# A change to a kernel

A Trainium2 kernel in raw Bass. Each change is traced through the code before it is run; then its result is given, and at the end why.

## The inputs

From the reference program:

~~~python
kernel_name = 'mk_xattn_seq_d1_seqx_r2_07db13'
_drawn_inputs = setup_inputs
def setup_inputs(seed: int=0):
    np.random.seed(seed)
    _w = jnp.asarray
    def _rec_inputs():
        import jax
        import jax.numpy as jnp
        _rk = jax.random.key(seed)
        x = -7.109e-05 + 0.9999 * jax.random.normal(jax.random.fold_in(_rk, 1), (8, 224, 512), jnp.float32)
        _lenS = 224 - jax.random.randint(jax.random.fold_in(_rk, 7), (8,), 0, max(1, 224 // 4) + 1, jnp.int32)
        _lenS2 = 750 - jax.random.randint(jax.random.fold_in(_rk, 8), (8,), 0, max(1, 750 // 4) + 1, jnp.int32)
        _ctx_1024P = jax.random.normal(jax.random.fold_in(_rk, 11), (8, 16, 512), jnp.float32)
        _ctx_1024c = jax.random.dirichlet(jax.random.fold_in(_rk, 511), 0.3 * jnp.ones((16,), jnp.float32), (8, 750))
        _ctx_1024t = jnp.einsum('bsk,bkd->bsd', _ctx_1024c, _ctx_1024P)
        _ctx_1024t = _ctx_1024t * jax.lax.rsqrt(jnp.mean(jnp.square(_ctx_1024t)) + 1e-12) * 0.953939
        ctx_1024 = -5.72187e-05 + 0.999849 * (_ctx_1024t + 0.3 * jax.random.normal(jax.random.fold_in(_rk, 611), (8, 750, 512), jnp.float32))
        return (x, ctx_1024)
    x, ctx_1024 = _rec_inputs()
    def _L0_xattn_setup():
        import jax, jax.numpy as jnp
        import numpy as np
        TOPK = 10
        NUM_HEADS = 16
        key = jax.random.key(seed)
        ks = jax.random.split(key, 8)
        B, N, S, D = (32, 1024, 1024, 512)
        sc = 1.0 / np.sqrt(D)
        return {'base_hidden': jax.random.normal(ks[0], (B, N, D), jnp.float32), 'scaffold_hidden': jax.random.normal(ks[1], (B, S, D), jnp.float32), 'in_proj_w': jax.random.normal(ks[2], (3 * D, D), jnp.float32) * sc, 'in_proj_b': jax.random.normal(ks[3], (3 * D,), jnp.float32) * 0.02, 'out_w': jax.random.normal(ks[4], (D, D), jnp.float32) * sc, 'out_b': jax.random.normal(ks[5], (D,), jnp.float32) * 0.02, 'score_w': jax.random.normal(ks[6], (1, D), jnp.float32) * sc, 'score_b': jax.random.normal(ks[7], (1,), jnp.float32) * 0.02}
    _L0_xattn_all = _L0_xattn_setup()
    _L0_xattn_in = {k: v for k, v in _L0_xattn_all.items() if k in ('in_proj_w', 'in_proj_b', 'out_w', 'out_b', 'score_w', 'score_b')}
    del _L0_xattn_all
    return {'x': x, 'ctx_1024': ctx_1024, 'L0_xattn_in_proj_w': _L0_xattn_in['in_proj_w'], 'L0_xattn_in_proj_b': _L0_xattn_in['in_proj_b'], 'L0_xattn_out_w': _L0_xattn_in['out_w'], 'L0_xattn_out_b': _L0_xattn_in['out_b'], 'L0_xattn_score_w': _L0_xattn_in['score_w'], 'L0_xattn_score_b': _L0_xattn_in['score_b']}
def setup_inputs(seed=0):
    import zlib
    import numpy as np
    out = dict(_drawn_inputs(seed))
    spreads = {}
    factors = {'L0_xattn_in_proj_b': 8.0, 'L0_xattn_out_b': 8.0}
    for name, (base, spread) in spreads.items():
        noise = np.random.default_rng([zlib.crc32(name.encode()), seed]).standard_normal(out[name].shape)
        drawn = base * np.exp(spread * noise) if base else spread * noise
        out[name] = jnp.asarray(drawn.astype(out[name].dtype))
    for name, factor in factors.items():
        out[name] = (out[name] * factor).astype(out[name].dtype)
    return out
~~~

## The kernel

This version passes the check below.

~~~python
from contextlib import ExitStack
import concourse.bass as bass
from concourse import mybir
F32 = mybir.dt.float32
I32 = mybir.dt.int32
U32 = mybir.dt.uint32
ALU = mybir.AluOpType
ACT = mybir.ActivationFunctionType
AX = mybir.AxisListType
RMAX = bass.bass_isa.ReduceOp.max
B, N, D, S = 8, 224, 512, 750
HEADS, TOPK = 16, 10
DH = D // HEADS
P = 128
DT = D // P
HPT = P // DH
S_T = 6
S_P = S // S_T
BANK_T = S_T // 2
X_P = N // 2
HQ = HEADS * TOPK
GROUPS = [(0, 2), (2, B)]
GB = max(b1 - b0 for b0, b1 in GROUPS)
BQ = B * TOPK
SCALE = float(DH) ** -0.5
LOWEST = -3.4028234663852886e38
QK_STEPS = DT + 1
QK_UNITS = 2 * QK_STEPS
WARM_SCORES, WARM_CHOICE, WARM_GATHER = 11, 14, 18
CTX_MAIN = 120
def build(nc, x, ctx_rows, ctx_cols, wq, wk, wv, wo, in_bias, out_b, score_w, score_b, out):
    x_rows = x.rearrange("b n d -> (b n) d")
    out_rows = out.rearrange("b n d -> (b n) d")
    x_pairs = x.rearrange("b (p j) d -> p b j d", j=2)
    out_pairs = out.rearrange("b (p j) d -> p b j d", j=2)
    stack = ExitStack()
    with stack:
        def sb(name, shape, dt=F32):
            return stack.enter_context(nc.sbuf_tensor(name, shape, dt))
        def ps(name, shape):
            return stack.enter_context(nc.psum_tensor(name, shape, F32))
        def sem(name):
            return stack.enter_context(nc.semaphore(name))
        x_sb = sb("x_sb", [X_P, B, 2, D])
        wq_sb = sb("wq_sb", [P, DT, D])
        wk_sb = sb("wk_sb", [P, DT, D])
        wv_sb = sb("wv_sb", [P, DT, D])
        wo_sb = sb("wo_sb", [P, DT, D])
        bias_sb = sb("bias_sb", [P, 3, DT])
        out_b_sb = sb("out_b_sb", [BQ, D])
        score_w_sb = sb("score_w_sb", [X_P, D])
        score_b_sb = sb("score_b_sb", [GB, 1])
        ctx_c = [sb(f"ctx_c{n}", [P, DT, S_T, S_P]) for n in range(2)]
        ctx_r = [sb(f"ctx_r{n}", [S_P, S_T, D]) for n in range(2)]
        ident = sb("ident", [P, P])
        ones = sb("ones", [P, P])
        own_batch = sb("own_batch", [GB, GB, TOPK])
        row_base_i = sb("row_base_i", [GB, len(GROUPS)], I32)
        row_base = sb("row_base", [GB, len(GROUPS)])
        products = [sb(f"product{j}", [X_P, D]) for j in range(2)]
        scores = sb("scores", [X_P, 2, B])
        score_rows = sb("score_rows", [GB, N])
        score_rest = sb("score_rest", [GB, N])
        top = sb("top", [GB, 16])
        top_idx = sb("top_idx", [GB, 16], U32)
        idx_diag = sb("idx_diag", [GB, len(GROUPS), BQ])
        row_idx = [sb(f"row_idx{g}", [b1 * TOPK, 1], U32) for g, (b0, b1) in enumerate(GROUPS)]
        picked = [sb(f"picked{g}", [b1 * TOPK, D]) for g, (b0, b1) in enumerate(GROUPS)]
        picked_T = [sb(f"picked_T{g}", [P, DT, b1 * TOPK]) for g, (b0, b1) in enumerate(GROUPS)]
        key_bias = sb("key_bias", [P, DT, P])
        q_diag = [sb(f"q_diag{g}", [P, DT, b1 - b0, HPT, TOPK])
                  for g, (b0, b1) in enumerate(GROUPS)]
        qk = sb("qk", [P, B, QK_STEPS, HQ])
        col_max = sb("col_max", [S_P, HQ])
        all_max = sb("all_max", [S_P, HQ])
        shift = sb("shift", [S_P, HQ])
        probs = [sb(f"probs{n}", [S_P, S_T, HQ]) for n in range(2)]
        prob_sum = [sb(f"prob_sum{n}", [S_P, HQ]) for n in range(2)]
        inv_sum = sb("inv_sum", [P, HQ])
        mix = sb("mix", [P, DT, HEADS, BQ])
        o_T = sb("o_T", [P, DT, BQ])
        y_sb = sb("y_sb", [BQ, D])
        logits_ps = [ps(f"logits_ps{n}", [P, 2, 512]) for n in range(2)]
        mix_ps = [ps(f"mix_ps{n}", [P, 512]) for n in range(2)]
        misc_ps = [ps(f"misc_ps{n}", [P, 512]) for n in range(2)]
        heads_ps = [misc_ps[1][:, :], misc_ps[0][:, :], logits_ps[1][:, 0, :], logits_ps[1][:, 1, :]]
        fold_ps = mix_ps + misc_ps
        x_in = [sem(f"x_in{b}") for b in range(B)]
        score_w_in, score_b_in, bias_in, out_b_in = sem("score_w_in"), sem("score_b_in"), sem("bias_in"), sem("out_b_in")
        wq_in, wk_in, wv_in, wo_in = sem("wq_in"), sem("wk_in"), sem("wv_in"), sem("wo_in")
        ctx_c_in = [sem(f"ctx_c_in{n}") for n in range(2)]
        ctx_r_in = [sem(f"ctx_r_in{n}") for n in range(2)]
        consts_cleared, consts_done, vec_consts = sem("consts_cleared"), sem("consts_done"), sem("vec_consts")
        scored, scores_T, topk_step = sem("scored"), sem("scores_T"), sem("topk_step")
        idx_diag_done, idx_moved, idx_ready = sem("idx_diag_done"), sem("idx_moved"), sem("idx_ready")
        gathered = [sem(f"gathered{g}") for g in range(len(GROUPS))]
        picked_T_ps, picked_T_done = sem("picked_T_ps"), sem("picked_T_done")
        q_ps, q_done = sem("q_ps"), sem("q_done")
        qk_ps, qk_done = sem("qk_ps"), sem("qk_done")
        logits_done, max_done, max_step, shift_done = sem("logits_done"), sem("max_done"), sem("max_step"), sem("shift_done")
        shifted, exp_done, sum_done, den_done = sem("shifted"), sem("exp_done"), sem("sum_done"), sem("den_done")
        inv_done = sem("inv_done")
        mix_ready = [sem(f"mix_ready{n}") for n in range(2)]
        mix_out = [sem(f"mix_out{n}") for n in range(2)]
        o_ps, o_done, y_ps, y_done = sem("o_ps"), sem("o_done"), sem("y_ps"), sem("y_done")
        x_copied, scattered = sem("x_copied"), sem("scattered")
        block = stack.enter_context(nc.Block())
        @block.sync
        def _(sp):
            def load_cols(b, n):
                sp.dma_start(ctx_c[n][:, :, :, :], ctx_cols[b, :, :, :, :]).then_inc(ctx_c_in[n], 16)
            def load_rows(b, n):
                sp.dma_start(ctx_r[n][0:CTX_MAIN, :, :], ctx_rows[b, 0:CTX_MAIN, :, :]).then_inc(ctx_r_in[n], 16)
                sp.dma_start(ctx_r[n][CTX_MAIN:S_P, :, :], ctx_rows[b, CTX_MAIN:S_P, :, :]).then_inc(ctx_r_in[n], 16)
            def load_x(b0, b1):
                for b in range(b0, b1):
                    sp.dma_start(x_sb[:, b, :, :], x_pairs[:, b, :, :]).then_inc(x_in[b], 16)
            def copy_x(b):
                sp.dma_start(out_pairs[:, b, :, :], x_sb[:, b, :, :]).then_inc(x_copied, 16)
            load_x(*GROUPS[0])
            sp.dma_start(wq_sb[:, :, :], wq).then_inc(wq_in, 16)
            sp.dma_start(wk_sb[:, :, :], wk).then_inc(wk_in, 16)
            load_x(GROUPS[1][0], GROUPS[1][0] + 2)
            sp.wait_ge(gathered[0], 16)
            load_cols(0, 0)
            load_cols(1, 1)
            load_x(GROUPS[1][0] + 2, B)
            load_rows(0, 0)
            load_rows(1, 1)
            for b in range(B):
                sp.wait_ge(x_in[b], 16)
            with sp.Fori(0, B // 2 - 1) as i:
                for n in range(2):
                    b = i * 2 + (2 + n)
                    sp.wait_ge(logits_done, i * 2 + (1 + n))
                    load_cols(b, n)
                    sp.wait_ge(mix_ready[1], i * 2 + (1 + n))
                    load_rows(b, n)
                    copy_x(i * 2 + n)
            copy_x(B - 2)
            copy_x(B - 1)
            sp.dma_start(wv_sb[:, :, :], wv).then_inc(wv_in, 16)
            sp.dma_start(wo_sb[:, :, :], wo).then_inc(wo_in, 16)
            sp.wait_ge(scattered, 16)
        @block.gpsimd
        def _(pool):
            pool.memset(ident[:, :], 0.0).then_inc(consts_cleared, 1)
            pool.memset(own_batch[:, :, :], 0.0).then_inc(consts_cleared, 1)
            pool.memset(idx_diag[:, :, :], 0.0).then_inc(consts_done, 1)
            pool.wait_ge(consts_cleared, 2)
            pool.affine_select(out=ident[:, :], in_=ident[:, :], compare_op=ALU.not_equal, fill=1.0,
                               base=0, pattern=[[-1, P]], channel_multiplier=1).then_inc(consts_done, 1)
            pool.affine_select(out=own_batch[:, :, :], in_=own_batch[:, :, :], compare_op=ALU.not_equal, fill=1.0,
                               base=0, pattern=[[-1, GB], [0, TOPK]], channel_multiplier=1).then_inc(consts_done, 1)
            pool.iota(row_base_i[:, :], pattern=[[GROUPS[1][0] * N, len(GROUPS)]], base=0, channel_multiplier=N)\
                .then_inc(consts_done, 1)
            def gather(g):
                pool.wait_ge(idx_ready, g + 1)
                pool.indirect_dma_start(out=picked[g][:, :], out_offset=None, in_=x_rows,
                                        in_offset=bass.IndirectOffsetOnAxis(ap=row_idx[g][:, 0:1], axis=0))\
                    .then_inc(gathered[g], 16)
            gather(0)
            for b in range(B):
                if b in (GROUPS[0][0], GROUPS[1][0]):
                    pool.wait_ge(qk_done, QK_UNITS if b < GROUPS[1][0] else 2 * QK_UNITS)
                pool.wait_ge(max_done, b + 1)
                pool.wait_ge(shifted, b)
                pool.tensor_tensor(col_max[:, :], col_max[:, :], qk[0:S_P, b, DT, :], ALU.add).then_inc(max_step, 1)
                pool.wait_ge(max_step, b * 2 + 1)
                pool.partition_all_reduce(all_max[:, :], col_max[:, :], S_P, RMAX).then_inc(max_step, 1)
                pool.wait_ge(max_step, b * 2 + 2)
                pool.tensor_tensor(shift[:, :], qk[0:S_P, b, DT, :], all_max[:, :], ALU.subtract).then_inc(shift_done, 1)
                if b == 1:
                    gather(1)
            pool.wait_ge(x_copied, 16 * B)
            pool.wait_ge(y_done, 2)
            pool.indirect_dma_start(out=out_rows, out_offset=bass.IndirectOffsetOnAxis(ap=row_idx[1][:, 0:1], axis=0),
                                    in_=y_sb[:, :], in_offset=None).then_inc(scattered, 16)
        @block.scalar
        def _(act):
            act.dma_start(score_w_sb[:, :], score_w.broadcast_to([X_P, D])).then_inc(score_w_in, 16)
            act.dma_start(score_b_sb[:, :], score_b.broadcast_to([GB, 1])).then_inc(score_b_in, 16)
            act.dma_start(bias_sb[:, :, :], in_bias).then_inc(bias_in, 16)
            def copy_queries(g):
                b0, b1 = GROUPS[g]
                act.wait_ge(picked_T_ps, g + 1)
                nc.scalar.activation(picked_T[g][:, :, :], misc_ps[1][:, 0:DT * b1 * TOPK]
                                     .rearrange("p (t q) -> p t q", t=DT), ACT.Copy).then_inc(picked_T_done, 1)
                for u in range(QK_UNITS):
                    half, step = u // QK_STEPS, u % QK_STEPS
                    act.wait_ge(qk_ps, g * QK_UNITS + u + 1)
                    nc.scalar.activation(
                        qk[:, b0:b1, step, half * (HQ // 2):(half + 1) * (HQ // 2)].rearrange("p b (e c) -> p e b c", e=2),
                        fold_ps[u % 4][:, 0:HQ // 2 * (b1 - b0)].rearrange("p (e b c) -> p e b c", e=2, b=b1 - b0),
                        ACT.Copy).then_inc(qk_done, 1)
            def exponential(b, n):
                act.wait_ge(shifted, b + 1)
                nc.scalar.activation(probs[n][:, :, :], probs[n][:, :, :], ACT.Exp, scale=SCALE).then_inc(exp_done, 1)
            copy_queries(0)
            act.dma_start(out_b_sb[:, :], out_b.broadcast_to([BQ, D])).then_inc(out_b_in, 16)
            exponential(0, 0)
            exponential(1, 1)
            copy_queries(1)
            with act.Fori(1, B // 2) as i:
                exponential(i * 2, 0)
                exponential(i * 2 + 1, 1)
        @block.vector
        def _(dve):
            def score(b):
                dve.wait_ge(x_in[b], 16)
                for j in range(2):
                    if b:
                        dve.wait_ge(scored, 2 * b + j - 1)
                    nc.vector.tensor_tensor_reduce(
                        out=products[j][:, :], in0=x_sb[:, b, j, :], in1=score_w_sb[:, :], scale=1.0, scalar=0.0,
                        op0=ALU.mult, op1=ALU.add, accum_out=scores[:, j, b:b + 1]).then_inc(scored, 1)
            def link(ins, step):
                ins.then_inc(topk_step, 1)
                dve.wait_ge(topk_step, step)
            def choose_eight(g):
                nb = GROUPS[g][1] - GROUPS[g][0]
                dve.wait_ge(scores_T, g + 1)
                link(nc.vector.tensor_scalar(
                    score_rows[0:nb, :].rearrange("b (p j) -> b j p", j=2),
                    misc_ps[1][0:nb, 0:N].rearrange("b (j p) -> b j p", j=2), score_b_sb[0:nb, 0:1], None, ALU.add),
                    6 * g + 1)
                link(nc.vector.max(top[0:nb, 0:8], score_rows[0:nb, :]), 6 * g + 2)
                nc.vector.max_index(top_idx[0:nb, 0:8], top[0:nb, 0:8], score_rows[0:nb, :]).then_inc(topk_step, 1)
                nc.vector.match_replace(score_rest[0:nb, :], top[0:nb, 0:8], score_rows[0:nb, :], LOWEST)\
                    .then_inc(topk_step, 1)
            def choose_rest(g):
                b0, b1 = GROUPS[g]
                nb = b1 - b0
                dve.wait_ge(topk_step, 6 * g + 4)
                link(nc.vector.max(top[0:nb, 8:16], score_rest[0:nb, :]), 6 * g + 5)
                link(nc.vector.max_index(top_idx[0:nb, 8:16], top[0:nb, 8:16], score_rest[0:nb, :]), 6 * g + 6)
                nc.vector.scalar_tensor_tensor(
                    out=idx_diag[0:nb, g, b0 * TOPK:b1 * TOPK].rearrange("p (b q) -> p b q", q=TOPK),
                    in0=top_idx[0:nb, 0:TOPK].unsqueeze(1).broadcast_to([nb, nb, TOPK]),
                    scalar=row_base[0:nb, g:g + 1], in1=own_batch[0:nb, 0:nb, :], op0=ALU.add, op1=ALU.mult)\
                    .then_inc(idx_diag_done, 1)
            def move_idx(g):
                dve.wait_ge(idx_moved, g + 1)
                nc.vector.tensor_copy(row_idx[g][:, :], misc_ps[1][0:GROUPS[g][1] * TOPK, N:N + 1]).then_inc(idx_ready, 1)
            def spread_queries(g):
                b0, b1 = GROUPS[g]
                nb = b1 - b0
                for half in range(2):
                    dve.wait_ge(q_ps, 2 * g + half + 1)
                    for h in range(HPT):
                        rows = slice(h * DH, (h + 1) * DH)
                        last = nc.vector.tensor_tensor(
                            q_diag[g][rows, 2 * half:2 * half + 2, :, h, :],
                            misc_ps[half][rows, 0:2 * nb * TOPK].rearrange("p (t b q) -> p t b q", t=2, b=nb),
                            bias_sb[rows, 0, 2 * half:2 * half + 2].unsqueeze(2).unsqueeze(3)
                            .broadcast_to([DH, 2, nb, TOPK]), ALU.add)
                    last.then_inc(q_done, 1)
            def tiles(n):
                return logits_ps[n][0:S_P, :, 0:BANK_T * HQ].rearrange("p k (t c) -> p k t c", t=BANK_T)
            def find_max(b, n):
                dve.wait_ge(logits_done, b + 1)
                nc.vector.tensor_reduce(col_max[:, :], tiles(n).rearrange("p k t c -> p c k t"), AX.XY, ALU.max)\
                    .then_inc(max_done, 1)
            def subtract_max(b, n, waits_mix):
                dve.wait_ge(shift_done, b + 1)
                if waits_mix:
                    dve.wait_ge(mix_ready[1], b - 1)
                nc.vector.tensor_tensor(
                    probs[n][:, :, :].rearrange("p (k t) c -> p k t c", k=2), tiles(n),
                    shift[:, :].unsqueeze(1).unsqueeze(2).broadcast_to([S_P, 2, BANK_T, HQ]), ALU.add)\
                    .then_inc(shifted, 1)
            def sum_probs(b, n, waits_den):
                dve.wait_ge(exp_done, b + 1)
                if waits_den:
                    dve.wait_ge(den_done, b - 1)
                nc.vector.tensor_reduce(prob_sum[n][:, :], probs[n][:, :, :].rearrange("p t c -> p c t"), AX.X, ALU.add)\
                    .then_inc(sum_done, 1)
            def invert(b):
                dve.wait_ge(den_done, b + 1)
                if not isinstance(b, int) or b:
                    dve.wait_ge(mix_out[1], b)
                nc.vector.reciprocal(inv_sum[:, :], misc_ps[0][:, 0:HQ]).then_inc(inv_done, 1)
            def normalise(b, half):
                dve.wait_ge(inv_done, b + 1)
                dve.wait_ge(mix_ready[half], b + 1)
                nc.vector.tensor_tensor(
                    mix[:, 2 * half:2 * half + 2, :, bass.ds(b * TOPK, TOPK)],
                    mix_ps[half][:, 0:2 * HQ].rearrange("p (t h q) -> p t h q", t=2, h=HEADS),
                    inv_sum[:, :].rearrange("p (h q) -> p h q", h=HEADS).unsqueeze(1).broadcast_to([P, 2, HEADS, TOPK]),
                    ALU.mult).then_inc(mix_out[half], 1)
            def batch(b, n, waits=True):
                find_max(b, n)
                subtract_max(b, n, waits)
                invert(b - 1)
                normalise(b - 1, 0)
                normalise(b - 1, 1)
                sum_probs(b, n, waits)
            def finish_heads():
                for e in range(DT):
                    dve.wait_ge(o_ps, e + 1)
                    nc.vector.tensor_tensor(o_T[:, e, :], heads_ps[e][:, 0:BQ],
                                            bias_sb[:, 2, e:e + 1].broadcast_to([P, BQ]), ALU.add).then_inc(o_done, 1)
            def finish_output():
                dve.wait_ge(out_b_in, 16)
                for half in range(2):
                    cols = slice(half * (D // 2), (half + 1) * (D // 2))
                    dve.wait_ge(y_ps, half + 1)
                    nc.vector.tensor_tensor(y_sb[:, cols], logits_ps[0][0:BQ, half, 0:D // 2], out_b_sb[:, cols],
                                            ALU.add).then_inc(y_done, 1)
            for g in range(len(GROUPS)):
                nc.vector.memset(q_diag[g][:, :, :, :, :], 0.0).then_inc(vec_consts, 1)
            nc.vector.memset(ones[:, :], 1.0).then_inc(vec_consts, 1)
            dve.wait_ge(consts_done, 4)
            nc.vector.tensor_copy(row_base[:, :], row_base_i[:, :]).then_inc(vec_consts, 1)
            dve.wait_ge(vec_consts, 4)
            dve.wait_ge(score_w_in, 16)
            score(0)
            score(1)
            dve.wait_ge(score_b_in, 16)
            choose_eight(0)
            choose_rest(0)
            move_idx(0)
            dve.wait_ge(bias_in, 16)
            nc.vector.tensor_copy(key_bias[:, :, :], bias_sb[:, 1, :].unsqueeze(2).broadcast_to([P, DT, P]))\
                .then_inc(vec_consts, 1)
            spread_queries(0)
            score(2)
            score(3)
            score(4)
            score(5)
            find_max(0, 0)
            score(6)
            score(7)
            subtract_max(0, 0, False)
            choose_eight(1)
            find_max(1, 1)
            choose_rest(1)
            sum_probs(0, 0, False)
            move_idx(1)
            subtract_max(1, 1, False)
            invert(0)
            normalise(0, 0)
            sum_probs(1, 1, False)
            normalise(0, 1)
            invert(1)
            normalise(1, 0)
            normalise(1, 1)
            spread_queries(1)
            find_max(2, 0)
            subtract_max(2, 0, True)
            sum_probs(2, 0, True)
            with dve.Fori(1, B // 2 - 1) as i:
                batch(i * 2 + 1, 1)
                batch(i * 2 + 2, 0)
            batch(B - 1, 1)
            invert(B - 1)
            normalise(B - 1, 0)
            normalise(B - 1, 1)
            finish_heads()
            finish_output()
        @block.tensor
        def _(pe):
            def keep_warm(n):
                for _ in range(n):
                    nc.tensor.matmul(logits_ps[1][:, 1, 0:P], ones[:, :], ones[:, :], start=True, stop=True)
            def transpose_scores(g):
                b0, b1 = GROUPS[g]
                pe.wait_ge(scored, 2 * b1)
                if g:
                    pe.wait_ge(qk_done, QK_UNITS)
                for j in range(2):
                    last = nc.tensor.transpose(misc_ps[1][0:b1 - b0, j * X_P:(j + 1) * X_P],
                                               scores[:, j, b0:b1], ident[0:X_P, 0:X_P])
                last.then_inc(scores_T, 1)
            def move_idx(g):
                pe.wait_ge(idx_diag_done, g + 1)
                for k in range(g + 1):
                    b0, b1 = GROUPS[k]
                    last = nc.tensor.matmul(misc_ps[1][0:GROUPS[g][1] * TOPK, N:N + 1],
                                            idx_diag[0:b1 - b0, k, 0:GROUPS[g][1] * TOPK], ones[0:b1 - b0, 0:1],
                                            start=(k == 0), stop=(k == g))
                last.then_inc(idx_moved, 1)
            def transpose_picked(g):
                nq = GROUPS[g][1] * TOPK
                pe.wait_ge(gathered[g], 16)
                if g:
                    pe.wait_ge(qk_done, g * QK_UNITS)
                for t in range(DT):
                    last = nc.tensor.transpose(misc_ps[1][:, t * nq:(t + 1) * nq], picked[g][:, t * P:(t + 1) * P],
                                               ident[0:nq, 0:nq])
                last.then_inc(picked_T_ps, 1)
            def project_queries(g):
                b0, b1 = GROUPS[g]
                nq = (b1 - b0) * TOPK
                pe.wait_ge(picked_T_done, g + 1)
                if g:
                    pe.wait_ge(inv_done, 2)
                for half in range(2):
                    for k in range(2):
                        e = 2 * half + k
                        for t in range(DT):
                            last = nc.tensor.matmul(misc_ps[half][:, k * nq:(k + 1) * nq], wq_sb[:, t, e * P:(e + 1) * P],
                                                    picked_T[g][:, t, b0 * TOPK:b1 * TOPK], start=(t == 0), stop=(t == DT - 1))
                    last.then_inc(q_ps, 1)
            def fold_keys(g):
                w = HPT * TOPK * (GROUPS[g][1] - GROUPS[g][0])
                pe.wait_ge(q_done, 2 * g + 1)
                for u in range(QK_UNITS):
                    half, step = u // QK_STEPS, u % QK_STEPS
                    if u >= 4:
                        pe.wait_ge(qk_done, g * QK_UNITS + u - 3)
                    elif u < 2 and g:
                        pe.wait_ge(mix_out[u], GROUPS[0][1])
                    if u == 3:
                        pe.wait_ge(q_done, 2 * g + 2)
                    for k in range(2):
                        e = 2 * half + k
                        keys = wk_sb[:, e, step * P:(step + 1) * P] if step < DT else key_bias[:, e, :]
                        last = nc.tensor.matmul(fold_ps[u % 4][:, k * w:(k + 1) * w], keys,
                                                q_diag[g][:, e, :, :, :].rearrange("p b h q -> p (b h q)"),
                                                start=True, stop=True)
                    last.then_inc(qk_ps, 1)
            def logits(b, n, use, waits_slot, between=None):
                pe.wait_ge(ctx_c_in[n], use * 16 + 16)
                if waits_slot:
                    pe.wait_ge(shifted, b - 1)
                for t in range(S_T):
                    for f in range(DT):
                        last = nc.tensor.matmul(
                            logits_ps[n][0:S_P, t // BANK_T, (t % BANK_T) * HQ:(t % BANK_T + 1) * HQ],
                            ctx_c[n][:, f, t, :], qk[:, b, f, :], start=(f == 0), stop=(f == DT - 1))
                    if between is not None and t == S_T // 2:
                        between()
                last.then_inc(logits_done, 1)
            def weigh(b, n, use, between=None):
                pe.wait_ge(ctx_r_in[n], use * 32 + 32)
                pe.wait_ge(exp_done, b + 1)
                for half in range(2):
                    if not isinstance(b, int) or b:
                        pe.wait_ge(mix_out[half], b)
                    for f in range(2):
                        for t in range(S_T):
                            c = (2 * half + f) * P
                            last = nc.tensor.matmul(mix_ps[half][:, f * HQ:(f + 1) * HQ], ctx_r[n][:, t, c:c + P],
                                                    probs[n][:, t, :], start=(t == 0), stop=(t == S_T - 1))
                    last.then_inc(mix_ready[half], 1)
                    if half == 0:
                        if between is not None:
                            between()
                        pe.wait_ge(sum_done, b + 1)
                        if not isinstance(b, int) or b:
                            pe.wait_ge(inv_done, b)
                        nc.tensor.matmul(misc_ps[0][:, 0:HQ], ones[0:S_P, :], prob_sum[n][:, :],
                                         start=True, stop=True).then_inc(den_done, 1)
            def project_values():
                pe.wait_ge(wv_in, 16)
                pe.wait_ge(shifted, B)
                pe.wait_ge(inv_done, B)
                for half in range(2):
                    pe.wait_ge(mix_out[half], B)
                    for e in range(DT):
                        for t in range(2 * half, 2 * half + 2):
                            for h in range(HPT):
                                c = e * P + h * DH
                                last = nc.tensor.matmul(heads_ps[e][h * DH:(h + 1) * DH, 0:BQ], wv_sb[:, t, c:c + DH],
                                                        mix[:, t, e * HPT + h, :],
                                                        start=(t == 0), stop=(t == DT - 1), skip_group_check=True)
                        if half:
                            last.then_inc(o_ps, 1)
            def project_output():
                for half in range(2):
                    cols = slice(half * (D // 2), (half + 1) * (D // 2))
                    for e in range(DT):
                        if half == 0:
                            pe.wait_ge(o_done, e + 1)
                        last = nc.tensor.matmul(logits_ps[0][0:BQ, half, 0:D // 2], o_T[:, e, :], wo_sb[:, e, cols],
                                                start=(e == 0), stop=(e == DT - 1))
                    last.then_inc(y_ps, 1)
            pe.wait_ge(consts_done, 4)
            pe.wait_ge(vec_consts, 3)
            keep_warm(WARM_SCORES)
            transpose_scores(0)
            keep_warm(WARM_CHOICE)
            move_idx(0)
            keep_warm(WARM_GATHER)
            transpose_picked(0)
            keep_warm(2)
            pe.wait_ge(wq_in, 16)
            project_queries(0)
            pe.wait_ge(wk_in, 16)
            pe.wait_ge(vec_consts, 5)
            fold_keys(0)
            keep_warm(2)
            pe.wait_ge(qk_done, QK_UNITS - 1)
            logits(0, 0, 0, False)
            logits(1, 1, 0, False, between=lambda: transpose_scores(1))
            weigh(0, 0, 0, between=lambda: move_idx(1))
            weigh(1, 1, 0, between=lambda: transpose_picked(1))
            project_queries(1)
            fold_keys(1)
            pe.wait_ge(qk_done, 2 * QK_UNITS - 1)
            pe.wait_ge(idx_ready, 2)
            logits(2, 0, 1, True)
            with pe.Fori(1, B // 2 - 1) as i:
                logits(i * 2 + 1, 1, i, True)
                weigh(i * 2, 0, i)
                logits(i * 2 + 2, 0, i + 1, True)
                weigh(i * 2 + 1, 1, i)
            logits(B - 1, 1, B // 2 - 1, True)
            weigh(B - 2, 0, B // 2 - 1)
            weigh(B - 1, 1, B // 2 - 1)
            project_values()
            pe.wait_ge(wo_in, 16)
            project_output()
def kernel(x, ctx_1024, L0_xattn_in_proj_w, L0_xattn_in_proj_b, L0_xattn_out_w, L0_xattn_out_b,
           L0_xattn_score_w, L0_xattn_score_b):
    import numpy as np
    import concourse.bacc as bacc
    from concourse.bass_utils import run_bass_kernel_spmd
    ctx = np.asarray(ctx_1024)
    in_w = np.asarray(L0_xattn_in_proj_w)
    def in_major(w):
        return w.reshape(D, DT, P).transpose(2, 1, 0)
    arrays = {
        "x": np.asarray(x),
        "ctx_rows": ctx.reshape(B, S_P, S_T, D),
        "ctx_cols": ctx.reshape(B, S_P, S_T, DT, P).transpose(0, 4, 3, 2, 1),
        "wq": in_major(in_w[0:D]),
        "wk": in_w[D:2 * D].reshape(DT, P, D).transpose(1, 0, 2),
        "wv": in_major(in_w[2 * D:3 * D]),
        "wo": in_major(np.asarray(L0_xattn_out_w)),
        "in_bias": np.asarray(L0_xattn_in_proj_b).reshape(3, DT, P).transpose(2, 0, 1),
        "out_b": np.asarray(L0_xattn_out_b).reshape(1, D),
        "score_w": np.asarray(L0_xattn_score_w).reshape(1, D),
        "score_b": np.asarray(L0_xattn_score_b).reshape(1, 1),
    }
    nc = bacc.Bacc("TRN2", target_bir_lowering=False, num_devices=1)
    feeds, args = {}, []
    for name, a in arrays.items():
        a = np.ascontiguousarray(a)
        feeds[name + "_dram"] = a
        args.append(nc.dram_tensor(name + "_dram", a.shape, mybir.dt.from_np(a.dtype), kind="ExternalInput").ap())
    out = nc.dram_tensor("out_dram", (B, N, D), F32, kind="ExternalOutput").ap()
    build(nc, *args, out)
    return run_bass_kernel_spmd(nc, [feeds], core_ids=[0]).results[0]["out_dram"]
~~~

## The check

Each version is built for the chip and then run in the instruction-level simulator with its race detector on. The run must end, and the outputs must be finite and agree with the reference within bounds. A version can fail by a data race, a semaphore race, a deadlock, NaN or inf, wrong values, a read of memory that it has not written, or a refusal by the build. The simulator fills memory that was never written with NaN and refuses most reads of bytes that still belong to an earlier tile.

## Change 1, to the kernel above

~~~diff
--- before.py
+++ after.py
@@ -26,7 +26,9 @@
 LOWEST = -3.4028234663852886e38
 QK_STEPS = DT + 1
 QK_UNITS = 2 * QK_STEPS
-WARM_SCORES, WARM_CHOICE, WARM_GATHER = 11, 14, 18
+WARM_SCORES, WARM_CHOICE = 11, 14
+FIRST = GROUPS[0][1]
+PART = 32
 CTX_MAIN = 120
 def build(nc, x, ctx_rows, ctx_cols, wq, wk, wv, wo, in_bias, out_b, score_w, score_b, out):
     x_rows = x.rearrange("b n d -> (b n) d")
@@ -57,6 +59,11 @@
         own_batch = sb("own_batch", [GB, GB, TOPK])
         row_base_i = sb("row_base_i", [GB, len(GROUPS)], I32)
         row_base = sb("row_base", [GB, len(GROUPS)])
+        row_name_i = sb("row_name_i", [X_P, FIRST, 2], I32)
+        row_name = sb("row_name", [X_P, FIRST, 2])
+        one_hot = sb("one_hot", [X_P, FIRST, 2, PART])
+        regroup = sb("regroup", [P, FIRST, TOPK])
+        parts = sb("parts", [P, D])
         products = [sb(f"product{j}", [X_P, D]) for j in range(2)]
         scores = sb("scores", [X_P, 2, B])
         score_rows = sb("score_rows", [GB, N])
@@ -64,8 +71,8 @@
         top = sb("top", [GB, 16])
         top_idx = sb("top_idx", [GB, 16], U32)
         idx_diag = sb("idx_diag", [GB, len(GROUPS), BQ])
-        row_idx = [sb(f"row_idx{g}", [b1 * TOPK, 1], U32) for g, (b0, b1) in enumerate(GROUPS)]
-        picked = [sb(f"picked{g}", [b1 * TOPK, D]) for g, (b0, b1) in enumerate(GROUPS)]
+        row_idx = sb("row_idx", [BQ, 1], U32)
+        picked = sb("picked", [BQ, D])
         picked_T = [sb(f"picked_T{g}", [P, DT, b1 * TOPK]) for g, (b0, b1) in enumerate(GROUPS)]
         key_bias = sb("key_bias", [P, DT, P])
         q_diag = [sb(f"q_diag{g}", [P, DT, b1 - b0, HPT, TOPK])
@@ -91,9 +98,11 @@
         ctx_c_in = [sem(f"ctx_c_in{n}") for n in range(2)]
         ctx_r_in = [sem(f"ctx_r_in{n}") for n in range(2)]
         consts_cleared, consts_done, vec_consts = sem("consts_cleared"), sem("consts_done"), sem("vec_consts")
+        regroup_step = sem("regroup_step")
         scored, scores_T, topk_step = sem("scored"), sem("scores_T"), sem("topk_step")
         idx_diag_done, idx_moved, idx_ready = sem("idx_diag_done"), sem("idx_moved"), sem("idx_ready")
-        gathered = [sem(f"gathered{g}") for g in range(len(GROUPS))]
+        hot_done, parts_ps, parts_done = sem("hot_done"), sem("parts_ps"), sem("parts_done")
+        gathered = sem("gathered")
         picked_T_ps, picked_T_done = sem("picked_T_ps"), sem("picked_T_done")
         q_ps, q_done = sem("q_ps"), sem("q_done")
         qk_ps, qk_done = sem("qk_ps"), sem("qk_done")
@@ -120,9 +129,8 @@
             load_x(*GROUPS[0])
             sp.dma_start(wq_sb[:, :, :], wq).then_inc(wq_in, 16)
             sp.dma_start(wk_sb[:, :, :], wk).then_inc(wk_in, 16)
+            load_cols(0, 0)
             load_x(GROUPS[1][0], GROUPS[1][0] + 2)
-            sp.wait_ge(gathered[0], 16)
-            load_cols(0, 0)
             load_cols(1, 1)
             load_x(GROUPS[1][0] + 2, B)
             load_rows(0, 0)
@@ -154,12 +162,19 @@
                                base=0, pattern=[[-1, GB], [0, TOPK]], channel_multiplier=1).then_inc(consts_done, 1)
             pool.iota(row_base_i[:, :], pattern=[[GROUPS[1][0] * N, len(GROUPS)]], base=0, channel_multiplier=N)\
                 .then_inc(consts_done, 1)
-            def gather(g):
-                pool.wait_ge(idx_ready, g + 1)
-                pool.indirect_dma_start(out=picked[g][:, :], out_offset=None, in_=x_rows,
-                                        in_offset=bass.IndirectOffsetOnAxis(ap=row_idx[g][:, 0:1], axis=0))\
-                    .then_inc(gathered[g], 16)
-            gather(0)
+            pool.iota(row_name_i[:, :, :], pattern=[[N, FIRST], [1, 2]], base=0, channel_multiplier=2)\
+                .then_inc(consts_done, 1)
+            pool.memset(one_hot[:, :, :, :], 0.0).then_inc(consts_done, 1)
+            pool.memset(regroup[:, :, :], 0.0).then_inc(regroup_step, 1)
+            for i in range(2 * FIRST):
+                pool.wait_ge(regroup_step, i + 1)
+                pool.affine_select(out=regroup[:, i // 2, :], in_=regroup[:, i // 2, :], compare_op=ALU.not_equal, fill=1.0,
+                                   base=-PART * i, pattern=[[-1, TOPK]], channel_multiplier=1).then_inc(regroup_step, 1)
+            def gather():
+                pool.wait_ge(idx_ready, 1)
+                pool.indirect_dma_start(out=picked[:, :], out_offset=None, in_=x_rows,
+                                        in_offset=bass.IndirectOffsetOnAxis(ap=row_idx[:, 0:1], axis=0))\
+                    .then_inc(gathered, 16)
             for b in range(B):
                 if b in (GROUPS[0][0], GROUPS[1][0]):
                     pool.wait_ge(qk_done, QK_UNITS if b < GROUPS[1][0] else 2 * QK_UNITS)
@@ -171,16 +186,19 @@
                 pool.wait_ge(max_step, b * 2 + 2)
                 pool.tensor_tensor(shift[:, :], qk[0:S_P, b, DT, :], all_max[:, :], ALU.subtract).then_inc(shift_done, 1)
                 if b == 1:
-                    gather(1)
+                    gather()
             pool.wait_ge(x_copied, 16 * B)
             pool.wait_ge(y_done, 2)
-            pool.indirect_dma_start(out=out_rows, out_offset=bass.IndirectOffsetOnAxis(ap=row_idx[1][:, 0:1], axis=0),
+            pool.indirect_dma_start(out=out_rows, out_offset=bass.IndirectOffsetOnAxis(ap=row_idx[:, 0:1], axis=0),
                                     in_=y_sb[:, :], in_offset=None).then_inc(scattered, 16)
         @block.scalar
         def _(act):
             act.dma_start(score_w_sb[:, :], score_w.broadcast_to([X_P, D])).then_inc(score_w_in, 16)
             act.dma_start(score_b_sb[:, :], score_b.broadcast_to([GB, 1])).then_inc(score_b_in, 16)
             act.dma_start(bias_sb[:, :, :], in_bias).then_inc(bias_in, 16)
+            def copy_parts():
+                act.wait_ge(parts_ps, 1)
+                nc.scalar.activation(parts[:, 0:D // 2], logits_ps[0][:, 0, 0:D // 2], ACT.Copy).then_inc(parts_done, 1)
             def copy_queries(g):
                 b0, b1 = GROUPS[g]
                 act.wait_ge(picked_T_ps, g + 1)
@@ -196,6 +214,7 @@
             def exponential(b, n):
                 act.wait_ge(shifted, b + 1)
                 nc.scalar.activation(probs[n][:, :, :], probs[n][:, :, :], ACT.Exp, scale=SCALE).then_inc(exp_done, 1)
+            copy_parts()
             copy_queries(0)
             act.dma_start(out_b_sb[:, :], out_b.broadcast_to([BQ, D])).then_inc(out_b_in, 16)
             exponential(0, 0)
@@ -239,9 +258,19 @@
                     in0=top_idx[0:nb, 0:TOPK].unsqueeze(1).broadcast_to([nb, nb, TOPK]),
                     scalar=row_base[0:nb, g:g + 1], in1=own_batch[0:nb, 0:nb, :], op0=ALU.add, op1=ALU.mult)\
                     .then_inc(idx_diag_done, 1)
-            def move_idx(g):
-                dve.wait_ge(idx_moved, g + 1)
-                nc.vector.tensor_copy(row_idx[g][:, :], misc_ps[1][0:GROUPS[g][1] * TOPK, N:N + 1]).then_inc(idx_ready, 1)
+            def mark_rows():
+                dve.wait_ge(idx_moved, 1)
+                nc.vector.tensor_tensor(
+                    one_hot[:, :, :, 0:TOPK],
+                    misc_ps[1][0:X_P, N:N + FIRST * TOPK].rearrange("p (b q) -> p b q", b=FIRST).unsqueeze(2)
+                    .broadcast_to([X_P, FIRST, 2, TOPK]),
+                    row_name[:, :, :].unsqueeze(3).broadcast_to([X_P, FIRST, 2, TOPK]), ALU.is_equal).then_inc(hot_done, 1)
+            def copy_parts():
+                dve.wait_ge(parts_ps, 2)
+                nc.vector.tensor_copy(parts[:, D // 2:D], logits_ps[0][:, 1, 0:D // 2]).then_inc(parts_done, 1)
+            def move_idx():
+                dve.wait_ge(idx_moved, 2)
+                nc.vector.tensor_copy(row_idx[:, :], misc_ps[1][0:BQ, N:N + 1]).then_inc(idx_ready, 1)
             def spread_queries(g):
                 b0, b1 = GROUPS[g]
                 nb = b1 - b0
@@ -312,14 +341,17 @@
             nc.vector.memset(ones[:, :], 1.0).then_inc(vec_consts, 1)
             dve.wait_ge(consts_done, 4)
             nc.vector.tensor_copy(row_base[:, :], row_base_i[:, :]).then_inc(vec_consts, 1)
-            dve.wait_ge(vec_consts, 4)
+            dve.wait_ge(consts_done, 6)
+            nc.vector.tensor_copy(row_name[:, :, :], row_name_i[:, :, :]).then_inc(vec_consts, 1)
+            dve.wait_ge(vec_consts, 5)
             dve.wait_ge(score_w_in, 16)
             score(0)
             score(1)
             dve.wait_ge(score_b_in, 16)
             choose_eight(0)
             choose_rest(0)
-            move_idx(0)
+            mark_rows()
+            copy_parts()
             dve.wait_ge(bias_in, 16)
             nc.vector.tensor_copy(key_bias[:, :, :], bias_sb[:, 1, :].unsqueeze(2).broadcast_to([P, DT, P]))\
                 .then_inc(vec_consts, 1)
@@ -336,7 +368,7 @@
             find_max(1, 1)
             choose_rest(1)
             sum_probs(0, 0, False)
-            move_idx(1)
+            move_idx()
             subtract_max(1, 1, False)
             invert(0)
             normalise(0, 0)
@@ -372,22 +404,40 @@
                     last = nc.tensor.transpose(misc_ps[1][0:b1 - b0, j * X_P:(j + 1) * X_P],
                                                scores[:, j, b0:b1], ident[0:X_P, 0:X_P])
                 last.then_inc(scores_T, 1)
-            def move_idx(g):
-                pe.wait_ge(idx_diag_done, g + 1)
-                for k in range(g + 1):
-                    b0, b1 = GROUPS[k]
-                    last = nc.tensor.matmul(misc_ps[1][0:GROUPS[g][1] * TOPK, N:N + 1],
-                                            idx_diag[0:b1 - b0, k, 0:GROUPS[g][1] * TOPK], ones[0:b1 - b0, 0:1],
-                                            start=(k == 0), stop=(k == g))
+            def spread_idx():
+                pe.wait_ge(idx_diag_done, 1)
+                nc.tensor.matmul(misc_ps[1][0:X_P, N:N + FIRST * TOPK], ones[0:FIRST, 0:X_P],
+                                 idx_diag[0:FIRST, 0, 0:FIRST * TOPK], start=True, stop=True).then_inc(idx_moved, 1)
+            def pick_rows():
+                pe.wait_ge(hot_done, 1)
+                for half in range(2):
+                    for b in range(FIRST):
+                        for j in range(2):
+                            at = (2 * b + j) * PART
+                            last = nc.tensor.matmul(logits_ps[0][at:at + PART, half, 0:D // 2], one_hot[:, b, j, :],
+                                                    x_sb[:, b, j, half * (D // 2):(half + 1) * (D // 2)],
+                                                    start=True, stop=True)
+                    last.then_inc(parts_ps, 1)
+            def join_rows():
+                pe.wait_ge(regroup_step, 2 * FIRST + 1)
+                pe.wait_ge(parts_done, 2)
+                for t in range(DT):
+                    last = nc.tensor.matmul(misc_ps[1][:, t * FIRST * TOPK:(t + 1) * FIRST * TOPK],
+                                            parts[:, t * P:(t + 1) * P],
+                                            regroup[:, :, :].rearrange("p b q -> p (b q)"), start=True, stop=True)
+                last.then_inc(picked_T_ps, 1)
+            def move_idx():
+                pe.wait_ge(idx_diag_done, 2)
+                for k, (b0, b1) in enumerate(GROUPS):
+                    last = nc.tensor.matmul(misc_ps[1][0:BQ, N:N + 1], idx_diag[0:b1 - b0, k, 0:BQ], ones[0:b1 - b0, 0:1],
+                                            start=(k == 0), stop=(k == 1))
                 last.then_inc(idx_moved, 1)
-            def transpose_picked(g):
-                nq = GROUPS[g][1] * TOPK
-                pe.wait_ge(gathered[g], 16)
-                if g:
-                    pe.wait_ge(qk_done, g * QK_UNITS)
+            def transpose_picked():
+                pe.wait_ge(gathered, 16)
+                pe.wait_ge(qk_done, QK_UNITS)
                 for t in range(DT):
-                    last = nc.tensor.transpose(misc_ps[1][:, t * nq:(t + 1) * nq], picked[g][:, t * P:(t + 1) * P],
-                                               ident[0:nq, 0:nq])
+                    last = nc.tensor.transpose(misc_ps[1][:, t * BQ:(t + 1) * BQ], picked[:, t * P:(t + 1) * P],
+                                               ident[0:BQ, 0:BQ])
                 last.then_inc(picked_T_ps, 1)
             def project_queries(g):
                 b0, b1 = GROUPS[g]
@@ -481,25 +531,24 @@
             keep_warm(WARM_SCORES)
             transpose_scores(0)
             keep_warm(WARM_CHOICE)
-            move_idx(0)
-            keep_warm(WARM_GATHER)
-            transpose_picked(0)
-            keep_warm(2)
+            spread_idx()
+            pick_rows()
+            join_rows()
             pe.wait_ge(wq_in, 16)
             project_queries(0)
             pe.wait_ge(wk_in, 16)
-            pe.wait_ge(vec_consts, 5)
+            pe.wait_ge(vec_consts, 6)
             fold_keys(0)
             keep_warm(2)
             pe.wait_ge(qk_done, QK_UNITS - 1)
             logits(0, 0, 0, False)
             logits(1, 1, 0, False, between=lambda: transpose_scores(1))
-            weigh(0, 0, 0, between=lambda: move_idx(1))
-            weigh(1, 1, 0, between=lambda: transpose_picked(1))
+            weigh(0, 0, 0, between=lambda: move_idx())
+            weigh(1, 1, 0, between=lambda: transpose_picked())
             project_queries(1)
             fold_keys(1)
             pe.wait_ge(qk_done, 2 * QK_UNITS - 1)
-            pe.wait_ge(idx_ready, 2)
+            pe.wait_ge(idx_ready, 1)
             logits(2, 0, 1, True)
             with pe.Fori(1, B // 2 - 1) as i:
                 logits(i * 2 + 1, 1, i, True)
~~~

### Trace

1. The hunks, in order.
 - Constants: `WARM_GATHER` goes; `FIRST` = 2 and `PART` = 32 arrive.
 - SBUF: new `row_name_i`, `row_name` [112,2,2], `one_hot` [112,2,2,32], `regroup` [128,2,10], `parts` [128,512]. `row_idx` and `picked` become single tensors of 80 rows.
 - Semaphores: new `regroup_step`, `hot_done`, `parts_ps`, `parts_done`; `gathered` becomes one semaphore.
 - SP: `load_cols(0, 0)` moves up and the gather wait goes.
 - Pool: an iota, two memsets and four `affine_select`s are added; `gather(0)` goes; the scatter uses the single `row_idx`.
 - ACT: `copy_parts` comes before `copy_queries(0)`.
 - DVE: `row_name` copy, `mark_rows`, `copy_parts`, one `move_idx`; `vec_consts` has one more increment.
 - PE: `spread_idx`, `pick_rows`, `join_rows` (banks `misc_ps[1]` and both of `logits_ps[0]`), one `move_idx`, one `transpose_picked`; waits `vec_consts` 6 and `idx_ready` 1.

2. Pool constants. `consts_done` increments are: idx_diag memset 1, ident 2, own_batch 3, row_base iota 4, row_name iota 5, one_hot memset 6. Can the waits for 4 on PE and DVE be met by other increments? All six come from Pool in issue order. The Trainium skill (TensorE page) calls GPSIMD strict FIFO per Q7, and an instruction completes when all eight cores have finished, so the fourth completion cannot be the sixth instruction's. The wait for 4 covers idx_diag, ident, own_batch and row_base_i. DVE's wait for 6 covers row_name_i and one_hot.

3. `regroup`. The memset makes `regroup_step` 1. Select i waits i+1: 1, 2, 3, 4, and the last raises it to 5. PE waits `2 * FIRST + 1` = 5. For select i the affine value is p − 32i − q, zero at p = 32i+q, so `regroup[32i+q, i//2, q]` = 1. i = 0 and 1 write batch 0, i = 2 and 3 batch 1. In-place selects on shared columns are separated by waits.

4. `vec_consts`. DVE increments: q_diag0, q_diag1, ones, row_base, row_name = 5, then key_bias = 6. DVE waits 5 before scoring, so `row_name` is complete for its same-engine reader `mark_rows`. PE waits 3 (ones written) and later 6 (key_bias written). The counts agree.

5. `spread_idx`. `ones[0:2, 0:112]` as stationary, `idx_diag[0:2, 0, 0:20]` moving, output [112,20] at columns 224 to 243 of `misc_ps[1]`, inside 512. Each column has one nonzero index of at most 447, plus a zero, so every partition receives the exact integer. DVE read the transposed scores in this bank before `idx_diag_done`, which PE waits at 1. No engine overlaps there.

6. `mark_rows`. It waits `idx_moved` 1. Does `row_name` name the rows as x is laid out? The iota gives 224b + j + 2p; `x_pairs` is `"b (p j) d -> p b j d"`, row 2p+j; `score_rows` uses the same (p j) order, and row_base adds 224b. They match. Inputs are one PSUM tensor and one SBUF tensor, which meets the skill's limit of one PSUM tensor input for VectorE. Both broadcast to [112,2,2,10], three free dims, the rank that `normalise` uses. Output columns 0:10 are written here; 10:32 stay zero from Pool, ordered by the wait for 6.

7. `pick_rows`. `hot_done` 1 orders the DVE write, and through DVE also Pool's memset and `x_in[0]`, `x_in[1]`, which DVE waited in `score`. Output partitions start at 0, 32, 64, 96, 32 wide; K = 112, N = 256. Do the four `start=True` matmuls in one bank wipe one another? The PSUM page makes the zero region bank × written quadrants, so each clears its own quadrant only, and each group is a single matmul. All 128 partitions of columns 0:256 are written in both banks, rows above 10 of each quadrant as zeros.

8. Copies of the parts. ACT waits `parts_ps` 1 and reads bank `[:, 0]`, while PE writes bank `[:, 1]`. DVE waits 2 and reads bank `[:, 1]`; ACT is then in the other bank. A PSUM collision needs the same bank, so none arises. Two engines raise `parts_done`; the only wait is for 2, the total, so either order satisfies it only when both have finished. The halves fill `parts` columns 0:256 and 256:512.

9. `join_rows`. For each t the output is parts[:, 128t:128t+128] transposed times regroup [128,20]: column b·10+q sums rows 64b+q and 64b+32+q, the j = 0 and j = 1 candidates. Exactly one is the chosen row and the other is zero. Columns 0:80 of `misc_ps[1]` are what `copy_queries(0)` reads with t=4, q=20. DVE's read of columns 224:244 ended before `hot_done`. `picked_T_ps` goes to 1.

10. Reuse afterwards. `project_queries(0)` overwrites `misc_ps[1]` after `picked_T_done` 1. `logits(0, ...)` overwrites `logits_ps[0]`; PE already waited `parts_done` 2, so both readers are finished. SP's early `load_cols(0, 0)` fills `ctx_c[0]` for the first time and only `logits(0)` reads it, behind `ctx_c_in[0]` 16; the next load into it waits `logits_done` 1.

11. Second group. `idx_diag_done` 2 → PE `move_idx` → `idx_moved` 2 → DVE `move_idx` → `idx_ready` 1 → Pool gather → `gathered` 16 → `transpose_picked`. `idx_moved` is 1 from `spread_idx`, then 2. `idx_diag` row blocks `[0:2, 0, 0:80]` and `[0:6, 1, 0:80]` are zero where DVE did not write. PE's last wait on `idx_ready` is 1 and the total is 1. `transpose_picked` covers column 224, but `gathered` implies that `row_idx` was already copied out.

12. Could a cycle form? DVE: `mark_rows` waits PE's `spread_idx`, which waits `choose_rest(0)`, earlier on DVE. `copy_parts` on DVE waits `pick_rows`, which waits `hot_done`, also earlier. ACT waits `parts_ps` 1, then `picked_T_ps` 1, which needs `parts_done` 2 from ACT's and DVE's earlier copies. Pool at b = 1 issues `shift_done` 2 before `gather()`, and DVE's `move_idx` precedes `subtract_max(1, 1, False)` and needs PE's `weigh(0)` middle part, which needs `exp_done` 1 and `idx_diag_done` 2; both are produced earlier. Pool without `gather(0)` first waits `qk_done` 10. No cycle.

13. Space. Growth is 16+16+512+80+2048 bytes, less one `picked` of 2048 and a small `row_idx`, about 0.6 KiB net. This is small, and no PSUM is added: 2·2+2+2 = 8 banks.

14. Numerics. A one-hot product plus zeros returns x up to the fp32 matmul's own rounding, and this feeds only queries of batches 0 and 1. The top-k choice and scatter rows do not depend on it.

15. No fault survives. The riskiest new access is PE's read of all 32 columns of `one_hot`, part written by Pool and part by DVE; `dve.wait_ge(consts_done, 6)` followed by `pe.wait_ge(hot_done, 1)` closes it. Some risk remains in the builder's view of the 32-column matmuls at partitions 32 to 96, the form `project_values` also has. The forecast is a pass.

Verdict before the run: it passes the check (chance of passing: 90 in 100).

### Result

The version passed the check. It also gave the right result on a Trainium2 chip.

## Why change 1 passed

A near version deadlocked:

~~~text
DeadlockException: Deadlock detected!
simulate(): machine quiescent with 7 timeline(s) still parked — deadlock:
  The program has branches, so an instruction said to be still to come may never run.
  Core 0: PE is stuck at I-843 (EventSemaphore, just before kernel.py:480): idx_ready (Sem129) is 1 and must be >= 2. Everything found on this core that adds to it has run; DVE I-417 (TensorCopy, kernel.py:273) is the last in program order.
  Core 0: SP is stuck at I-1244 (FusedRegOps, just before kernel.py:120): logits_done (Sem140) is 2 and must be >= 3. PE I-867 (Matmult, kernel.py:480) would add 1, but comes 24 instructions after I-843, where PE is stuck; 3 more instructions would add to it.
[cut]
~~~

From that version to this one:

~~~diff
--- before.py
+++ after.py
@@ -421,10 +421,9 @@
             def join_rows():
                 pe.wait_ge(regroup_step, 2 * FIRST + 1)
-                for half in range(2):
-                    pe.wait_ge(parts_done, 2)
-                    for t in range(2 * half, 2 * half + 2):
-                        last = nc.tensor.matmul(misc_ps[1][:, t * FIRST * TOPK:(t + 1) * FIRST * TOPK],
-                                                parts[:, t * P:(t + 1) * P],
-                                                regroup[:, :, :].rearrange("p b q -> p (b q)"), start=True, stop=True)
+                pe.wait_ge(parts_done, 2)
+                for t in range(DT):
+                    last = nc.tensor.matmul(misc_ps[1][:, t * FIRST * TOPK:(t + 1) * FIRST * TOPK],
+                                            parts[:, t * P:(t + 1) * P],
+                                            regroup[:, :, :].rearrange("p b q -> p (b q)"), start=True, stop=True)
                 last.then_inc(picked_T_ps, 1)
             def move_idx():
@@ -550,5 +549,5 @@
             fold_keys(1)
             pe.wait_ge(qk_done, 2 * QK_UNITS - 1)
-            pe.wait_ge(idx_ready, 2)
+            pe.wait_ge(idx_ready, 1)
             logits(2, 0, 1, True)
             with pe.Fori(1, B // 2 - 1) as i:
~~~

The easiest break is the count on `idx_ready`. In the passing kernel `move_idx(g)` ran twice on DVE, so PE's `pe.wait_ge(idx_ready, 2)` could be met. After the change only one DVE instruction, the `tensor_copy` into `row_idx` in `move_idx()`, increments it, because the first group's rows now go through `mark_rows` and the one-hot matmuls. The total is 1, and `pe.wait_ge(idx_ready, 1)` before `logits(2, 0, 1, True)` matches it; Pool's `gather()` also waits for 1.

The near version kept the 2. Its message says so: PE is stuck at I-843, `idx_ready (Sem129) is 1 and must be >= 2`, and everything found that adds to it has run, DVE's TensorCopy I-417 last. SP then starves on `logits_done`, which is 2 and must reach 3, since PE's next increment comes 24 instructions after I-843. The rule, from the code and the message, is that a wait above the sum of all increments never ends.

The `join_rows` difference is inert: the near version waited for `parts_done` 2 in both halves, the same threshold twice, and the four matmuls are the same.

The trace in hindsight. The forecast was right. Step 11 decided it: "PE's last wait on `idx_ready` is 1 and the total is 1". Steps 2, 3, 4 and 8 recount the other semaphores correctly: 6, 5, 6 and 2. Step 13 is right in "16+16+512+80+2048 bytes": per partition `row_name_i` and `row_name` are 2·2·4 = 16 each, `one_hot` is 2·2·32·4 = 512, `regroup` 80 and `parts` 2048, and "about 0.6 KiB net" is 2672 − 2048 = 624 bytes, less the small dropped `row_idx`. Step 15 left a doubt about 32-column matmuls at partitions 32 to 96; the build, the simulator run and the correct chip result settle it for this kernel.

To carry over. When a change removes one of several increments of a semaphore, add up the increments that remain and lower every threshold on it that counted the removed one, including waits on other engines far from the edited block.
